# A change to a kernel

A Trainium2 kernel in raw Bass. Each change is traced through the code before it is run; then its result is given, and at the end why.

## The inputs

From the reference program:

~~~python
kernel_name = 'mk_recurrent_d1_jaxref_r8_281d79'
~~~

The reference program's inputs, by name, type and shape:

~~~text
L0_attn_x: float32 [16, 256, 128]
L0_attn_Wq: float32 [128, 128]
L0_attn_Aq: float32 [128, 8]
L0_attn_Bq: float32 [8, 128]
L0_attn_Wk: float32 [128, 128]
L0_attn_Ak: float32 [128, 8]
L0_attn_Bk: float32 [8, 128]
L0_attn_Wv: float32 [128, 128]
L0_attn_Av: float32 [128, 8]
L0_attn_Bv: float32 [8, 128]
L0_attn_Wp: float32 [128, 128]
L0_ffn_W1: float32 [8, 128, 512]
L0_ffn_b1: float32 [8, 512]
L0_ffn_W2: float32 [8, 512, 128]
L0_ffn_b2: float32 [8, 128]
L0_ffn_Wr: float32 [128, 8]
L0_ffn_br: float32 [8]
~~~

## The kernel

This version passes the check below. Parts that the changes do not touch are left out, as marked.

~~~python
from contextlib import ExitStack
import numpy as np
import concourse.bass as bass
import concourse.mybir as mybir
F32 = mybir.dt.float32
BF16 = mybir.dt.bfloat16
I32 = mybir.dt.int32
U32 = mybir.dt.uint32
ALU = mybir.AluOpType
ACT = mybir.ActivationFunctionType
AX = mybir.AxisListType
P = 128
NB, T, D = 16, 256, 128
NT = NB * T // P
H, DH = 16, 8
NP = H // 2
BLK = 64
NBLK = T // BLK
RANK = 8
LORA_SCALE = 16 / RANK
E, HID = 8, 512
VL = BLK
NC_H = HID // P
W2, NB1, CROW = HID, HID + NC_H * D, HID + NC_H * D + NC_H
WB = CROW + D
SLOT_TILES = (NB * T + E * (P - 1)) // P
ROW, ROW_TOKEN = D + 16, D
SLOT_ROWS = (SLOT_TILES + 3) // 4 * 4
ROWS_PER_P = SLOT_ROWS
EPS = 1e-5
LN_GROUPS = (slice(0, 4), slice(4, 8), slice(8, NT))
NEG = -1e30
PLACES_BOTH = ((2,), (5,), ())
PLACES_Q = ((0, 1), (3,), (4,))
PLACES_K = ((3, 4), (0,), (1,))
COPIES = [len(both) + len(q) + len(k) for both, q, k in zip(PLACES_BOTH, PLACES_Q, PLACES_K)]
PART_BUFS = 4
ROW_STEP = 8
CONST_SLOT, MAX_SLOT = 6, 7
FIRST_MAX, MAX_STEP = ROW_STEP + MAX_SLOT, 2 * ROW_STEP
MAX_PARTS = 4
HALF = 64
STACKS = 4
XT = ((0, 1), (1, 2)) + tuple((b, b + 2) for b in range(2, NB, 2))
NX = len(XT)
XT_OF = {b: m for m, (b0, b1) in enumerate(XT) for b in range(b0, b1)}
NORM_VEC, NORM_ACT = (0, 1), (2, 4, 5)
NORM_POOL = tuple(n for n in range(NT) if n not in NORM_VEC + NORM_ACT)
UNITS = ([(3, (p, p + 1)) for p in range(0, NP, 2)] + [(2, (p, p + 1)) for p in range(0, NP, 2)]
         + [(1, tuple(range(p, p + 4))) for p in (0, 4)] + [(0, tuple(range(NP)))])
NU = len(UNITS)
GROUPS = ((0, 1), (2, 3), (4, 5), (6, 7), (8, 9), (10,))
NG = len(GROUPS)
BURSTS = ((0, 1, 2, 3), (4, 5, 6, 7), (8, 9, 10))
NPV = len(BURSTS)
BURST_OF = {u: n for n, units in enumerate(BURSTS) for u in units}
BURST_AT = {2: (0, 0), 4: (0, 1), 0: (1, 2)}
PROBS = 8
AHEAD = 4
TURN_O, PROJECT, TURN_MAX, TURN_BACK, VALUES_OF, OUT = 1, 1, 2, 3, 3, 4
FIRST_SCATTER = NG + 2
FIRST_TILE = FIRST_SCATTER + NT + 3
TURNS = list(range(FIRST_TILE, FIRST_TILE + SLOT_TILES))
PLACES = [divmod(g, NG) for g in TURNS + [TURNS[-1] + 1]]
TILES_AT = {place: (t,) for t, place in enumerate(PLACES)}
SCATTER_AT = {divmod(FIRST_SCATTER + n, NG): n for n in range(NT)}
QUADS = (SLOT_TILES + 3) // 4
ROWS_PLACE = divmod(FIRST_TILE - 1, NG)
TURN_AT = {PLACES[max(4 * q - 2, 0)]: q for q in range(1, QUADS)} | {ROWS_PLACE: 0}
ROWS_AT = {PLACES[4 * q - 6]: q for q in range(2, QUADS)}
ZERO_CHUNKS = 5
CLEAR_AT = {(0, 0): 0, (0, 1): 1, (0, 2): 2, (0, 4): 3, (0, 5): 4}
EXPERT_AT = {(1 + e // 2, 4 + e % 2): e for e in range(E)}
K_ON_ACT = 2
CROW_AT = (5, 1)
CROW_SPREAD_AT = (5, 2)
XT_AT = {(0, g): (2 * g + 3, 2 * g + 4) for g in range((NX - 3) // 2)}
LOGITS_AT = {(0, g + 1): ms for (_, g), ms in XT_AT.items()}
CHOOSE_AT, COUNT_AT, RANK_AT = (0, 4), (0, 5), (1, 0)
CHUNK = 4
CHUNKS = NT // CHUNK
FIRST_LOAD = TURNS[-1] + 3
LOAD_AT = {divmod(FIRST_LOAD + c, NG): c for c in range(CHUNKS)}
GATE_AT = {divmod(FIRST_LOAD + 2 + c, NG): c for c in range(CHUNKS)}
PRODUCT_AT = {divmod(i * NG + g + 1, NG): c for (i, g), c in GATE_AT.items()}
GATED_AT = {max(divmod(i * NG + g + 1, NG), (2 * c + 3, 0)): c for (i, g), c in PRODUCT_AT.items() if c < CHUNKS - 1}
POOL_ADDS = 4
STORE_AT = {divmod(i * NG + g + 2, NG): c for (i, g), c in GATED_AT.items()}
def bank_uses():
    vec, act = [], []
# ... lines 91 to 104 left out
    for i in range(NB):
        for g, units in enumerate(GROUPS):
# ... lines 107 to 125 left out
                act.append(("counts",))
            if (i, g) == RANK_AT:
                vec.append(("rank",))
            if (i, g) == CROW_AT:
                vec.append(("crow",))
            if (i, g) == CROW_SPREAD_AT:
                vec += [("crow", 0), ("crow", 1)]
# ... lines 133 to 142 left out
VEC, ACTS = bank_uses()
def program(nc, x, w_dense, lora, br, b1, w_experts, const_f32, const_bf16, const_rows, zero_rows, out):
    x_tiles = x.rearrange("b (j p) d -> p (b j) d", p=P)
    out_tiles = out.rearrange("b (j p) d -> p (b j) d", p=P)
    xs_dram = nc.dram_tensor("sorted_rows", [SLOT_ROWS * P, ROW], F32).ap()
    y_dram = nc.dram_tensor("expert_rows", [(NT + SLOT_ROWS) * P, D], F32).ap()
    y_tiles = y_dram[0:NT * P].rearrange("(n p) d -> p n d", p=P)
    const_bf16, const_rows, zero_rows = (a.bitcast(BF16) for a in (const_bf16, const_rows, zero_rows))
    ctx = ExitStack()
    with ctx:
        def sb(name, shape, dt=F32):
            return ctx.enter_context(nc.sbuf_tensor(name, shape, dt))
        def sem(name):
            return ctx.enter_context(nc.semaphore(name))
        banks = [ctx.enter_context(nc.psum_tensor(f"bank{i}", [P, 512], F32)) for i in range(8)]
        vec_bank, act_bank, pv_bank = banks[0:4], banks[4:7], banks[7]
        cf = sb("cf", [P, 2 * P + 64 + NT + ROWS_PER_P])
        ident_f = cf[:, 0:P]
        ones_f = cf[:, P:2 * P]
        iota8 = cf[:, 2 * P:2 * P + 8]
        iota_tile = cf[0:1, 2 * P + 8:2 * P + 8 + SLOT_TILES]
        of_half = cf[:, 2 * P + 50:2 * P + 52]
        token_ids = cf[:, 2 * P + 64:2 * P + 64 + NT]
        spare_ids = cf[:, 2 * P + 64 + NT:]
        cb = sb("cb", [P, 2 * BLK + 2 * P + 2 * (NT + 1) * E + 2], BF16)
        mask_qk = cb[:, 0:BLK]
        mask_kq = cb[:, BLK:2 * BLK]
# ... lines 170 to 185 left out
        b1_cols = sb("b1_cols", [P, E, NC_H, E])
        zeros = sb("zeros", [P, D])
        x_all = sb("x_all", [P, NT, D])
        rows_all = sb("rows_all", [P, NT, ROW])
        xn_all = rows_all[:, :, 0:D]
        xnT_all = sb("xnT_all", [P, NB, T])
        s_all = xnT_all[:, :, :].rearrange("p b (j d) -> p (b j) d", d=D)
        stats = sb("stats", [P, NT, 6])
# ... lines 194 to 197 left out
        logits = sb("logits", [P, NT, E])
        onehot_b = sb("onehot_b", [P, NT, E], BF16)
        tile_counts = sb("tile_counts", [P, 2, P], BF16)
        r32 = sb("r32", [P, 4, NT])
        r8 = sb("r8", [P, 8, E])
        r8i = sb("r8i", [P, 2, E], I32)
        slot_of = sb("slot_of", [P, NT], U32)
        te_cmp = sb("te_cmp", [1, SLOT_TILES, E])
        te_f = sb("te_f", [1, 2, SLOT_TILES])
        tile_expert = sb("tile_expert", [1, SLOT_TILES], I32)
# ... lines 208 to 221 left out
        w_all = sb("w_all", [P, E, WB])
        w_slots = sb("w_slots", [P, 3, WB])
        w_slot = [w_slots[:, r] for r in range(3)]
        xs_slot = sb("xs_slot", [P, 2, 4, ROW])
        token_of = sb("token_of", [P, SLOT_ROWS], U32)
        xsT_slot = sb("xsT_slot", [P, 2, 4, P])
        crow_diag = hT[0:E, :, :, :].rearrange("p r c k -> p (r c k)").rearrange("p (e d) -> p e d", e=E)
        clear_src = w_all[:, :, :].rearrange("p e f -> p (e f)")[:, 0:ROWS_PER_P * ROW].rearrange("p (r d) -> p r d", d=ROW)
        rt = xs_slot[:, :, :, :].rearrange("p r j d -> p (r j d)")[:, 0:3 * NT * E].rearrange("p (c n) -> p c n", c=3)
        y_slot = sb("y_slot", [P, 3, D])
        y_tok = xn_all
        gate_e = [w_slot[r][:, 0:CHUNK * D].rearrange("p (j d) -> p j d", d=D) for r in range(2)]
        names = """x_in0 x_in1 x_in2 x_in3 x_in4 dense_in ident_in masks_in biases_in zero_src zero_rows_src zeros_out lora_ps w_eff_done experts_in
            var_done std_done nmr_done dve_seq xn_vec xn_pool xn_act lg_done part1_done part2_done part3_done
            q1_out0 q1_out1 q1_out2 q1_out3 q2_out0 q2_out1 q2_out2 q2_out3 q3_out0 q3_out1 q3_out2 q3_out3 nmax_zero max_zeroed0 max_zeroed1
            const_rows_in vd_zero vd_one onehot_done counts_done slots_done tile_expert_done scattered row_pads ids_done spare_src tokens_kept
            max_in0 max_in1 nmax1 nmax_r nmax2 nmax3
            v_half_done pv_ps oT_done rz_done b1_done b1_cols_done crow_diag_done
            w_done xs_in0 xs_in1 y_out0 y_out1 y_out2
            gathered0 gathered1 gathered2 gathered3 gathered4 gathered5 gathered6 gathered7 tanh_done gate_done gated_done
            added added_vec last_done stored""".split()
        S = {n: sem(n) for n in names}
        vec_full, vec_empty = ([sem(f"vec_{n}{k}") for k in range(4)] for n in ("full", "empty"))
        act_full, act_empty = ([sem(f"act_{n}{k}") for k in range(3)] for n in ("full", "empty"))
        def wait(eng, name, value):
            if value > 0:
                eng.wait_ge(S[name], value)
# ... lines 249 to 251 left out
        def wait_vec_full(eng, *key):
            k, use = VEC[key]
            eng.wait_ge(vec_full[k], use + 1)
            return vec_bank[k], vec_empty[k]
        def wait_act_full(eng, *key):
            k, use = ACTS[key]
            eng.wait_ge(act_full[k], use + 1)
            return act_bank[k], act_empty[k]
        def wait_vec_emptied(eng, *key):
            k, use = VEC[key]
            eng.wait_ge(vec_empty[k], use + 1)
        def wait_act_emptied(eng, *key):
            k, use = ACTS[key]
            eng.wait_ge(act_empty[k], use + 1)
        def store_q(eng, b, part):
            eng.wait_ge(S[f"part{part + 1}_done"], b + 1)
            for c in PLACES_Q[part]:
                eng.dma_start(q_all[c::ROW_STEP, b % STACKS], parts[:, b % PART_BUFS, part, 0]).then_inc(S[f"q{part + 1}_out{b % PART_BUFS}"], 16)
        def store_k(eng, b, part):
            eng.wait_ge(S[f"part{part + 1}_done"], b + 1)
            for c in PLACES_K[part]:
                eng.dma_start(k_all[c::ROW_STEP, b % STACKS], parts[:, b % PART_BUFS, part, 1]).then_inc(S[f"q{part + 1}_out{b % PART_BUFS}"], 16)
        block = ctx.enter_context(nc.Block())
        @block.sync
        def _(sp):
# ... lines 277 to 285 left out
            def clear_max_rows(b):
                wait_act_emptied(sp, "scores", b - STACKS, NU - 1)
                sp.dma_start(q_all[FIRST_MAX::MAX_STEP, b % STACKS], zero_rows.rearrange("x (p t) -> x p t", p=NP)).then_inc(S[f"max_zeroed{b % 2}"], 16)
            def store_both(b, part):
                sp.wait_ge(S[f"part{part + 1}_done"], b + 1)
                for c in PLACES_BOTH[part]:
                    sp.dma_start(qk_all[c::ROW_STEP, b % STACKS].rearrange("x p s t -> x p (s t)"),
                                 parts[:, b % PART_BUFS, part].rearrange("p s t -> p (s t)")).then_inc(S[f"q{part + 1}_out{b % PART_BUFS}"], 16)
            def load_max_rows(b):
                wait_act_emptied(sp, "nmax", b)
                sp.dma_start(q_all[FIRST_MAX::MAX_STEP, b % STACKS], nmaxT[b % 2][:, :]).then_inc(S[f"max_in{b % 2}"], 16)
            def clear_rows(c):
                if c == 0:
                    sp.wait_ge(S["zero_rows_src"], 1)
                rows = ROWS_PER_P // ZERO_CHUNKS
                sp.dma_start(xs_dram.rearrange("(p n r) d -> p n (r d)", p=P, n=ZERO_CHUNKS)[:, c],
                             clear_src[:, c * rows:(c + 1) * rows].rearrange("p r d -> p (r d)")).then_inc(S["zeros_out"], 16)
            for b in range(AHEAD):
                for part in range(3):
                    store_both(b, part)
# ... lines 306 to 308 left out
            load_max_rows(0)
            def load_expert(e):
                sp.dma_start(w_all[:, e, 0:NB1], w_experts[e]).then_inc(S["experts_in"], 16)
            def load_rows(q):
                tiles = min(4, SLOT_TILES - 4 * q)
                if q == 0:
                    sp.wait_ge(S["scattered"], 16 * NT)
                if q >= 2:
                    k, use = ACTS["rows", q - 2]
                    sp.wait_ge(act_full[k], use + 1)
                    sp.wait_ge(S["tokens_kept"], q - 1)
                sp.dma_start(xs_slot[:, q % 2, 0:tiles, :],
                             xs_dram[4 * q * P:(4 * q + tiles) * P].rearrange("(j p) d -> p j d", p=P)).then_inc(S[f"xs_in{q % 2}"], 16)
            def load_y(c):
                if c == 0:
                    for r in range(3):
                        sp.wait_ge(S[f"y_out{r}"], 16 * (SLOT_TILES // 3))
                tiles = slice(CHUNK * c, CHUNK * (c + 1))
                sp.dma_start(y_tok[:, tiles, :], y_tiles[:, tiles, :]).then_inc(S[f"gathered{c}"], 16)
# ... lines 328 to 334 left out
            for i in range(NB):
                for g in range(NG):
# ... lines 337 to 346 left out
                        if i > 0 and i + 3 < NB:
                            store_q(sp, i + 3, 2)
                            store_k(sp, i + 3, 2)
                    if (i, g) in CLEAR_AT:
                        clear_rows(CLEAR_AT[i, g])
                    if (i, g) in EXPERT_AT:
                        if EXPERT_AT[i, g] == 0:
                            sp.wait_ge(S["zeros_out"], 16 * ZERO_CHUNKS)
                        load_expert(EXPERT_AT[i, g])
                    if (i, g) == ROWS_PLACE:
                        load_rows(0)
                        load_rows(1)
                    if (i, g) in ROWS_AT:
                        load_rows(ROWS_AT[i, g])
                    if (i, g) in LOAD_AT:
                        load_y(LOAD_AT[i, g])
                    if (i, g) in STORE_AT:
# ... lines 364 to 373 left out
        def _(pool):
            pool.memset(zeros[:, :], 0.0).then_inc(S["zero_src"], 1)
            for r in range(2):
                pool.memset(v_diag[r][:, :, :, :], 0.0).then_inc(S["vd_zero"], 1)
            for r in range(2):
                pool.memset(nmax[r][:, :, :, :], 0.0).then_inc(S["nmax_zero"], 1)
            pool.memset(rows_all[:, :, D:], 0.0).then_inc(S["row_pads"], 1)
            pool.wait_ge(S["vd_zero"], 2)
            pool.wait_ge(S["ident_in"], 16)
            for r in range(2):
                pool.tensor_copy(v_halves[r][:, :, :, DH], of_half.unsqueeze(1).to_broadcast([P, NBLK * NP, 2])).then_inc(S["vd_one"], 1)
            pool.wait_ge(S["row_pads"], 1)
            pool.tensor_copy(rows_all[:, :, ROW_TOKEN].bitcast(U32), token_ids).then_inc(S["ids_done"], 1)
            def clear_rows():
                pool.memset(clear_src, 0.0).then_inc(S["spare_src"], 1)
                pool.wait_ge(S["spare_src"], 1)
                pool.tensor_copy(clear_src[:, :, ROW_TOKEN].bitcast(U32), spare_ids).then_inc(S["zero_rows_src"], 1)
            def third_part(b):
                r = b % PART_BUFS
                wait(pool, f"q3_out{r}", 16 * COPIES[2] * (b // PART_BUFS))
                pool.wait_ge(S["part2_done"], b + 1)
                pool.tensor_tensor(parts[:, r, 2], rem[:, b % 2], parts[:, r, 1], ALU.subtract).then_inc(S["part3_done"], 1)
            def normalise(n):
                pool.tensor_scalar(xn_all[:, n, :], x_all[:, n, :], rstd[:, n:n + 1], nmr[:, n:n + 1], ALU.mult, ALU.add).then_inc(S["xn_pool"], 1)
            def scatter(n):
                pool.indirect_dma_start(xs_dram[:, :], bass.IndirectOffsetOnAxis(slot_of[:, n:n + 1], axis=0),
                                        rows_all[:, n, :], None).then_inc(S["scattered"], 16)
            def keep_tokens(q):
                pool.wait_ge(S[f"xs_in{q % 2}"], 16 * (q // 2 + 1))
                tiles = min(4, SLOT_TILES - 4 * q)
                pool.tensor_copy(token_of[:, 4 * q:4 * q + tiles], xs_slot[:, q % 2, 0:tiles, ROW_TOKEN].bitcast(U32)).then_inc(S["tokens_kept"], 1)
            def scatter_y(t):
                wait_vec_emptied(pool, "y", t)
                pool.wait_ge(S["tokens_kept"], t // 4 + 1)
                pool.indirect_dma_start(y_dram[:, :], bass.IndirectOffsetOnAxis(token_of[:, t:t + 1], axis=0),
                                        y_slot[:, t % 3, :], None).then_inc(S[f"y_out{t % 3}"], 16)
            def add_x(c):
                pool.wait_ge(S["gated_done"], c + 1)
                tiles = slice(CHUNK * c, CHUNK * (c + 1))
                pool.tensor_tensor(y_tok[:, tiles, :], y_tok[:, tiles, :], x_all[:, tiles, :], ALU.add).then_inc(S["added"], 1)
            pool.wait_ge(S["nmr_done"], 1)
            normalise(3)
            clear_rows()
            third_part(0)
            pool.wait_ge(S["nmr_done"], 2)
            normalise(6)
# ... lines 420 to 425 left out
                normalise(n)
            for i in range(NB):
                for g, units in enumerate(GROUPS):
                    if (i, g) in SCATTER_AT:
                        n = SCATTER_AT[i, g]
                        if n == 0:
                            pool.wait_ge(S["ids_done"], 1)
                            pool.wait_ge(S["slots_done"], 1)
                            pool.wait_ge(S["zeros_out"], 16 * ZERO_CHUNKS)
                            pool.wait_ge(S["xn_vec"], len(NORM_VEC))
                            pool.wait_ge(S["xn_pool"], len(NORM_POOL))
                            pool.wait_ge(S["xn_act"], len(NORM_ACT))
                        wait_act_full(pool, "scores", i, units[0])
                        scatter(n)
                    if g == PROJECT + 1 and i + AHEAD < NB:
                        third_part(i + AHEAD)
                    if (i, g) in TURN_AT:
                        keep_tokens(TURN_AT[i, g])
                    for t in TILES_AT.get((i, g), ()):
                        if t > 0:
                            scatter_y(t - 1)
# ... lines 447 to 449 left out
        def _(act):
            act.dma_start(lora_sb, lora).then_inc(S["dense_in"], 16)
            act.dma_start(dense[:, :], w_dense).then_inc(S["dense_in"], 16)
            act.wait_ge(S["zero_src"], 1)
            act.activation(ln[:, 7, 0:1], zeros[:, 0:1], ACT.Sqrt)
            def load_const_rows(j):
                act.dma_start(qk_all[CONST_SLOT + j::ROW_STEP].rearrange("x b p s t -> x b (p s t)"),
                              const_rows[j].unsqueeze(1).to_broadcast([P // ROW_STEP, STACKS, 2 * NP * T])).then_inc(S["const_rows_in"], 16)
            load_const_rows(0)
            def deviation(group):
# ... lines 460 to 462 left out
            def normalise(n):
                act.wait_ge(S["nmr_done"], 1 if n < 4 else 2)
                act.activation(xn_all[:, n, :], x_all[:, n, :], ACT.Identity, bias=nmr[:, n:n + 1], scale=rstd[:, n:n + 1]).then_inc(S["xn_act"], 1)
            def keep_xT(m):
                b0, b1 = XT[m]
                bank, emptied = wait_act_full(act, "xT", m)
                act.activation(xnT_all[:, b0:b1, :].rearrange("p b t -> p (b t)"), bank[:, 0:(b1 - b0) * T], ACT.Copy).then_inc(emptied, 1)
# ... lines 470 to 539 left out
            def turn_rows(q):
                bank, emptied = wait_act_full(act, "rows", q)
                tiles = min(4, SLOT_TILES - 4 * q)
                act.activation(xsT_slot[:, q % 2, 0:tiles, :].rearrange("p j k -> p (j k)"), bank[:, 0:tiles * P], ACT.Copy).then_inc(emptied, 1)
            def copy_weights(t):
                e = act.value_load(tile_expert[0:1, t:t + 1], min_val=0, max_val=E - 1)
                if t >= 3:
                    wait_vec_emptied(act, "y", t - 3)
                act.activation(w_slot[t % 3], w_all[:, bass.ds(e, 1), :].rearrange("p o f -> p (o f)"), ACT.Copy).then_inc(S["w_done"], 1)
# ... lines 549 to 553 left out
            for i in range(NB):
                for g, units in enumerate(GROUPS):
# ... lines 556 to 577 left out
                    if (i, g) == ROWS_PLACE:
                        act.wait_ge(S["tile_expert_done"], 1)
                        act.wait_ge(S["b1_done"], 1)
                        act.wait_ge(S["experts_in"], 16 * E)
                        for h in range(2):
                            wait_vec_emptied(act, "crow", h)
                        copy_weights(0)
                    for m in XT_AT.get((i, g), ()):
                        keep_xT(m)
                    if (i, g) == COUNT_AT:
# ... lines 588 to 598 left out
        def _(dve):
            seq = [0]
            def then(ins):
                seq[0] += 1
                ins.then_inc(S["dve_seq"], 1)
                dve.wait_ge(S["dve_seq"], seq[0])
# ... lines 605 to 626 left out
            def normalise(n):
                dve.tensor_scalar(xn_all[:, n, :], x_all[:, n, :], rstd[:, n:n + 1], nmr[:, n:n + 1], ALU.mult, ALU.add).then_inc(S["xn_vec"], 1)
# ... lines 629 to 645 left out
            dve.tensor_scalar(w_eff[:, 0, :], w_eff[:, 0, :], float(DH) ** -0.5, None, ALU.mult).then_inc(S["w_eff_done"], 1)
# ... lines 647 to 694 left out
                dve.tensor_tensor(onehot_b[:, :, :], iota3, r32[:, 1, :].unsqueeze(2).to_broadcast(shape), ALU.is_equal).then_inc(S["onehot_done"], 1)
# ... lines 696 to 705 left out
            def token_slots():
                bank, emptied = wait_vec_full(dve, "rank")
                dve.tensor_tensor(m3[1], bank[:, 0:NT * E].rearrange("p (n e) -> p n e", e=E),
                                  r8[:, 4, :].unsqueeze(1).to_broadcast(shape), ALU.add).then_inc(emptied, 1)
                wait_vec_emptied(dve, "rank")
                then(dve.tensor_tensor(m3[2], m3[1], onehot_b[:, :, :], ALU.mult))
                then(dve.tensor_reduce(r32[:, 3, :], m3[2], AX.X, ALU.add))
                dve.tensor_copy(slot_of[:, :], r32[:, 3, :]).then_inc(S["slots_done"], 1)
            def tile_experts():
                te_shape = [1, SLOT_TILES, E]
                then(dve.tensor_tensor(te_cmp[:, :, :], iota_tile.unsqueeze(2).to_broadcast(te_shape),
                                       r8[0:1, 2, :].unsqueeze(1).to_broadcast(te_shape), ALU.is_ge))
                then(dve.tensor_reduce(te_f[:, 0, :], te_cmp[:, :, :], AX.X, ALU.add))
                then(dve.tensor_scalar(te_f[:, 1, :], te_f[:, 0, :], float(E - 1), None, ALU.min))
                dve.tensor_copy(tile_expert[:, :], te_f[:, 1, :]).then_inc(S["tile_expert_done"], 1)
            def bias_columns():
                dve.wait_ge(S["biases_in"], 32)
                dve.tensor_scalar(w_all[:, :, NB1:CROW], b1_sb[:, :, :], -1.0, None, ALU.mult).then_inc(S["b1_done"], 1)
                then(dve.tensor_scalar(b1_cols[:, :, :, :], b1_sb[:, :, :].unsqueeze(3).to_broadcast([P, E, NC_H, E]), 0.0, None, ALU.max))
                flat = b1_cols[:, :, :, :].rearrange("p e c k -> p (e c k)")
                for c in range(NC_H):
                    dve.tensor_copy(flat[:, c * E::NC_H * E + 1][:, 0:E], b1_sb[:, :, c]).then_inc(S["b1_cols_done"], 1)
# ... lines 728 to 765 left out
            def crow_to_diag():
                bank, emptied = wait_vec_full(dve, "crow")
                dve.tensor_tensor(crow_diag, bank[0:E, 0:D].unsqueeze(1).to_broadcast([E, E, D]),
                                  ident_f[0:E, 0:E].unsqueeze(2).to_broadcast([E, E, D]), ALU.mult).then_inc(emptied, 1)
# ... lines 770 to 780 left out
            def add_x(c, tiles):
                dve.wait_ge(S["gated_done"], c + 1)
                dve.tensor_tensor(y_tok[:, tiles, :], y_tok[:, tiles, :], x_all[:, tiles, :], ALU.add).then_inc(S["added_vec"], 1)
            for i in range(NB):
                for g, units in enumerate(GROUPS):
# ... lines 786 to 800 left out
                    if (i, g) == RANK_AT:
                        segments()
                        token_slots()
                    if (i, g) == (2, 1):
                        tile_experts()
                    if (i, g) == (2, 3):
                        bias_columns()
                    if (i, g) == CROW_AT:
                        crow_to_diag()
                    if (i, g) == CROW_SPREAD_AT:
# ... lines 811 to 836 left out
        def _(pe):
            def begin_vec(*key):
                k, use = VEC[key]
                if use > 0:
                    pe.wait_ge(vec_empty[k], use)
                return vec_bank[k], vec_full[k]
            def begin_act(*key):
                k, use = ACTS[key]
                if use > 0:
                    pe.wait_ge(act_empty[k], use)
                return act_bank[k], act_full[k]
# ... lines 848 to 859 left out
                for sem_name, tiles in (("xn_vec", NORM_VEC), ("xn_act", NORM_ACT), ("xn_pool", NORM_POOL)):
# ... lines 861 to 890 left out
            def count_tiles():
                pe.wait_ge(S["onehot_done"], 1)
                bank, full = begin_act("counts")
                oh = onehot_b[:, :, :].rearrange("p n e -> p (n e)")
                for h in range(2):
                    last = pe.matmul(bank[:, h:h + 1], oh[:, h * P:(h + 1) * P], one_b, start=(h == 0), stop=True, skip_group_check=True)
                last.then_inc(full, 1)
            def rank():
                wait_act_emptied(pe, "counts")
                bank, full = begin_vec("rank")
                pe.matmul(bank[:, 0:NT * E], before_b, onehot_b[:, :, :].rearrange("p n e -> p (n e)"), start=True, stop=False,
                          skip_group_check=True)
                for h in range(2):
                    for c0, c1 in ((0, NT * E), (NT * E, (NT + 1) * E)):
                        last = pe.matmul(bank[:, c0:c1], tile_counts[:, h, :], later_b[:, h, c0:c1], start=False, stop=(h == 1), skip_group_check=True)
                last.then_inc(full, 1)
            def stack_ready(b):
                for part in range(3):
                    pe.wait_ge(S[f"q{part + 1}_out{b % PART_BUFS}"], 16 * COPIES[part] * (b // PART_BUFS + 1))
                if b >= STACKS:
                    pe.wait_ge(S[f"max_zeroed{b % 2}"], 16 * ((b - STACKS) // 2 + 1))
# ... lines 912 to 1006 left out
                                     start=(j == 0), stop=True, skip_group_check=True)
                last.then_inc(full, 1)
            def turn_rows(q):
                pe.wait_ge(S[f"xs_in{q % 2}"], 16 * (q // 2 + 1))
                bank, full = begin_act("rows", q)
                for j in range(min(4, SLOT_TILES - 4 * q)):
                    last = pe.transpose(bank[:, j * P:(j + 1) * P], xs_slot[:, q % 2, j, 0:D], ident_f)
                last.then_inc(full, 1)
            def hidden(t):
                pe.wait_ge(S["w_done"], t + 1)
                wait_act_emptied(pe, "rows", t // 4)
                bank, full = begin_vec("hidden", t)
                for c in range(NC_H):
# ... lines 1020 to 1029 left out
            def constant_rows():
                pe.wait_ge(S["experts_in"], 16 * E)
                pe.wait_ge(S["b1_cols_done"], NC_H)
                bank, full = begin_vec("crow")
                for e in range(E):
                    for c in range(NC_H):
                        pe.matmul(bank[0:E, 0:D], b1_cols[:, e, c, :], w_all[:, e, W2 + c * D:W2 + (c + 1) * D], start=(e == 0 and c == 0), stop=False)
                pe.matmul(bank[0:E, 0:D], ones_f[0:E, 0:E], b2_sb, start=False, stop=True).then_inc(full, 1)
# ... lines 1038 to 1064 left out
            for i in range(NB):
                for g, units in enumerate(GROUPS):
# ... lines 1067 to 1089 left out
                        count_tiles()
                    if (i, g) == RANK_AT:
                        rank()
                    if (i, g) == CROW_AT:
                        constant_rows()
                    if (i, g) == CROW_SPREAD_AT:
                        spread_rows(0)
# ... lines 1097 to 1108 left out
def shape_constants():
    def bf16_bits(a):
        u = np.asarray(a, np.float32).view(np.uint32)
        return ((u + 0x7fff + ((u >> 16) & 1)) >> 16).astype(np.uint16)
    def value(bits):
        return (bits.astype(np.uint32) << 16).view(np.float32)
    f = np.zeros((P, 2 * P + 64 + NT + ROWS_PER_P), np.float32)
    f[:, 0:P] = np.eye(P)
    f[:, P:2 * P] = 1.0
    f[:, 2 * P:2 * P + E] = np.arange(E) - E
    f[:, 2 * P + 8:2 * P + 8 + SLOT_TILES] = np.arange(SLOT_TILES)
    f[0:BLK, 2 * P + 50] = 1
    f[BLK:, 2 * P + 51] = 1
    f[:, 2 * P + 64:2 * P + 64 + NT] = np.arange(P)[:, None] + P * np.arange(NT)
    f[:, 2 * P + 64 + NT:] = NT * P + np.arange(P * ROWS_PER_P).reshape(P, ROWS_PER_P)
    i, j = np.arange(P)[:, None] % BLK, np.arange(BLK)[None, :]
    n, m = np.arange(P)[:, None], np.arange(P)[None, :]
    rows, columns = np.arange(NT * E)[:, None], np.arange((NT + 1) * E)[None, :]
# ... lines 1127 to 1142 left out
    rows = np.stack([a.reshape(2, 2 * DH, NP, T) for a in (q, k)], axis=3).reshape(2, 2 * DH, 2 * NP * T)
    return f, bf16_bits(b), bf16_bits(rows)
def kernel(L0_attn_x, L0_attn_Wq, L0_attn_Aq, L0_attn_Bq, L0_attn_Wk, L0_attn_Ak, L0_attn_Bk, L0_attn_Wv, L0_attn_Av,
# ... lines 1146 to 1169 left out
    args = [nc.dram_tensor(n, a.shape, mybir.dt.from_np(a.dtype), kind="ExternalInput").ap() for n, a in arrays.items()]
    out = nc.dram_tensor("out", (NB, T, D), F32, kind="ExternalOutput").ap()
# ... lines 1172 to 1175 left out
~~~

## The check

Each version is built for the chip and then run in the instruction-level simulator with its race detector on. The run must end, and the outputs must be finite and agree with the reference within bounds. A version can fail by a data race, a semaphore race, a deadlock, NaN or inf, wrong values, a read of memory that it has not written, or a refusal by the build. The simulator fills memory that was never written with NaN and refuses most reads of bytes that still belong to an earlier tile. The race detector takes semaphore waits and drains, with what follows from them, as order. Queue order serves between TensorE's matmuls and transposes, except in the row-tile case below; on another engine it does not order a compute instruction's write after an earlier compute instruction's read, whatever the distance. It also counts as data races, when nothing orders them, two engines on one PSUM bank and 32-partition quadrant, reads included; two matmuls from different row tiles of one tiling mode into one bank and quadrant; and two Pool instructions in which different Q7 cores both read or both write the same 16 partitions, the cores being counted from each operand's start partition. A wait on an engine's compute instruction covers its earlier compute instructions. Most reads of SBUF or PSUM bytes last written under another tensor's name are refused, padding included.

## Change 1, to the kernel above

~~~diff
--- before.py
+++ after.py
@@ -24,9 +24,7 @@
 W2, NB1, CROW = HID, HID + NC_H * D, HID + NC_H * D + NC_H
 WB = CROW + D
 SLOT_TILES = (NB * T + E * (P - 1)) // P
-ROW, ROW_TOKEN = D + 16, D
 SLOT_ROWS = (SLOT_TILES + 3) // 4 * 4
-ROWS_PER_P = SLOT_ROWS
 EPS = 1e-5
 LN_GROUPS = (slice(0, 4), slice(4, 8), slice(8, NT))
 NEG = -1e30
@@ -58,28 +56,31 @@
 PROBS = 8
 AHEAD = 4
 TURN_O, PROJECT, TURN_MAX, TURN_BACK, VALUES_OF, OUT = 1, 1, 2, 3, 3, 4
-FIRST_SCATTER = NG + 2
-FIRST_TILE = FIRST_SCATTER + NT + 3
-TURNS = list(range(FIRST_TILE, FIRST_TILE + SLOT_TILES))
-PLACES = [divmod(g, NG) for g in TURNS + [TURNS[-1] + 1]]
+ROWS_TURN = 2 * NG + 4
+TILE_OFFSETS = (1, 2, 4, 5)
+TURNS = [ROWS_TURN + t // 4 * NG + TILE_OFFSETS[t % 4] for t in range(SLOT_TILES + 1)]
+PLACES = [divmod(g, NG) for g in TURNS]
 TILES_AT = {place: (t,) for t, place in enumerate(PLACES)}
-SCATTER_AT = {divmod(FIRST_SCATTER + n, NG): n for n in range(NT)}
 QUADS = (SLOT_TILES + 3) // 4
-ROWS_PLACE = divmod(FIRST_TILE - 1, NG)
-TURN_AT = {PLACES[max(4 * q - 2, 0)]: q for q in range(1, QUADS)} | {ROWS_PLACE: 0}
-ROWS_AT = {PLACES[4 * q - 6]: q for q in range(2, QUADS)}
-ZERO_CHUNKS = 5
-CLEAR_AT = {(0, 0): 0, (0, 1): 1, (0, 2): 2, (0, 4): 3, (0, 5): 4}
-EXPERT_AT = {(1 + e // 2, 4 + e % 2): e for e in range(E)}
+ROWS_PLACE = divmod(ROWS_TURN, NG)
+TURN_AT = {PLACES[4 * q - 2]: q for q in range(1, QUADS)} | {ROWS_PLACE: 0}
+FETCH_AT = {divmod(ROWS_TURN - 3, NG): (0, 1), divmod(ROWS_TURN - 2, NG): (2, 3)}
+FETCH_AT |= {divmod(ROWS_TURN - 1 + j, NG): (4 + j,) for j in range(4)}
+FETCH_AT |= {PLACES[t - 8]: (t,) for t in range(8, SLOT_TILES)}
+EXPERT_AT = {(0, g): g for g in range(NG)} | {(1, 1): 6, (1, 2): 7}
+KEEP_ROWS_AT = {(0, 3): 0, (0, 4): 1, (0, 5): 2, (1, 4): 3}
 K_ON_ACT = 2
-CROW_AT = (5, 1)
-CROW_SPREAD_AT = (5, 2)
+CROW_AT = (2, 2)
+CROW_SPREAD_AT = (2, 3)
 XT_AT = {(0, g): (2 * g + 3, 2 * g + 4) for g in range((NX - 3) // 2)}
 LOGITS_AT = {(0, g + 1): ms for (_, g), ms in XT_AT.items()}
 CHOOSE_AT, COUNT_AT, RANK_AT = (0, 4), (0, 5), (1, 0)
+HOT_AT = {(1, 1): "high", (1, 2): 0, (1, 3): 1, (1, 4): "ids"}
+HOT_VEC, HOT_POOL = (0, 1), (2, 3)
+IDS_AT = (1, 5)
 CHUNK = 4
 CHUNKS = NT // CHUNK
-FIRST_LOAD = TURNS[-1] + 3
+FIRST_LOAD = TURNS[-1] + 2
 LOAD_AT = {divmod(FIRST_LOAD + c, NG): c for c in range(CHUNKS)}
 GATE_AT = {divmod(FIRST_LOAD + 2 + c, NG): c for c in range(CHUNKS)}
 PRODUCT_AT = {divmod(i * NG + g + 1, NG): c for (i, g), c in GATE_AT.items()}
@@ -126,6 +127,8 @@
                 act.append(("counts",))
             if (i, g) == RANK_AT:
                 vec.append(("rank",))
+            if (i, g) == IDS_AT:
+                vec.append(("ids",))
             if (i, g) == CROW_AT:
                 vec.append(("crow",))
             if (i, g) == CROW_SPREAD_AT:
@@ -144,7 +147,8 @@
 def program(nc, x, w_dense, lora, br, b1, w_experts, const_f32, const_bf16, const_rows, zero_rows, out):
     x_tiles = x.rearrange("b (j p) d -> p (b j) d", p=P)
     out_tiles = out.rearrange("b (j p) d -> p (b j) d", p=P)
-    xs_dram = nc.dram_tensor("sorted_rows", [SLOT_ROWS * P, ROW], F32).ap()
+    xn_dram = nc.dram_tensor("normalised_rows", [NT * P, D], F32).ap()
+    xn_tiles = xn_dram.rearrange("(n p) d -> p n d", p=P)
     y_dram = nc.dram_tensor("expert_rows", [(NT + SLOT_ROWS) * P, D], F32).ap()
     y_tiles = y_dram[0:NT * P].rearrange("(n p) d -> p n d", p=P)
     const_bf16, const_rows, zero_rows = (a.bitcast(BF16) for a in (const_bf16, const_rows, zero_rows))
@@ -156,14 +160,17 @@
             return ctx.enter_context(nc.semaphore(name))
         banks = [ctx.enter_context(nc.psum_tensor(f"bank{i}", [P, 512], F32)) for i in range(8)]
         vec_bank, act_bank, pv_bank = banks[0:4], banks[4:7], banks[7]
-        cf = sb("cf", [P, 2 * P + 64 + NT + ROWS_PER_P])
+        cf = sb("cf", [P, 3 * P + 64 + NT + SLOT_ROWS])
         ident_f = cf[:, 0:P]
         ones_f = cf[:, P:2 * P]
         iota8 = cf[:, 2 * P:2 * P + 8]
         iota_tile = cf[0:1, 2 * P + 8:2 * P + 8 + SLOT_TILES]
         of_half = cf[:, 2 * P + 50:2 * P + 52]
-        token_ids = cf[:, 2 * P + 64:2 * P + 64 + NT]
-        spare_ids = cf[:, 2 * P + 64 + NT:]
+        iota_slot = cf[:, 2 * P + 8:2 * P + 8 + SLOT_ROWS]
+        place1 = cf[:, 2 * P + 52:2 * P + 53]
+        tile_ids = cf[:, 2 * P + 64:2 * P + 64 + NT]
+        spare_ids = cf[:, 2 * P + 64 + NT:2 * P + 64 + NT + SLOT_ROWS]
+        iota_row = cf[:, 2 * P + 64 + NT + SLOT_ROWS:]
         cb = sb("cb", [P, 2 * BLK + 2 * P + 2 * (NT + 1) * E + 2], BF16)
         mask_qk = cb[:, 0:BLK]
         mask_kq = cb[:, BLK:2 * BLK]
@@ -186,8 +193,7 @@
         b1_cols = sb("b1_cols", [P, E, NC_H, E])
         zeros = sb("zeros", [P, D])
         x_all = sb("x_all", [P, NT, D])
-        rows_all = sb("rows_all", [P, NT, ROW])
-        xn_all = rows_all[:, :, 0:D]
+        xn_all = sb("xn_all", [P, NT, D])
         xnT_all = sb("xnT_all", [P, NB, T])
         s_all = xnT_all[:, :, :].rearrange("p b (j d) -> p (b j) d", d=D)
         stats = sb("stats", [P, NT, 6])
@@ -198,10 +204,11 @@
         logits = sb("logits", [P, NT, E])
         onehot_b = sb("onehot_b", [P, NT, E], BF16)
         tile_counts = sb("tile_counts", [P, 2, P], BF16)
-        r32 = sb("r32", [P, 4, NT])
+        r32 = sb("r32", [P, 6, NT])
+        r32i = sb("r32i", [P, 2, NT], I32)
+        r40 = sb("r40", [P, 2, SLOT_ROWS])
         r8 = sb("r8", [P, 8, E])
         r8i = sb("r8i", [P, 2, E], I32)
-        slot_of = sb("slot_of", [P, NT], U32)
         te_cmp = sb("te_cmp", [1, SLOT_TILES, E])
         te_f = sb("te_f", [1, 2, SLOT_TILES])
         tile_expert = sb("tile_expert", [1, SLOT_TILES], I32)
@@ -222,19 +229,22 @@
         w_all = sb("w_all", [P, E, WB])
         w_slots = sb("w_slots", [P, 3, WB])
         w_slot = [w_slots[:, r] for r in range(3)]
-        xs_slot = sb("xs_slot", [P, 2, 4, ROW])
+        xs_slot = sb("xs_slot", [P, 2, 4, D])
+        from_row = sb("from_row", [P, SLOT_ROWS], U32)
         token_of = sb("token_of", [P, SLOT_ROWS], U32)
         xsT_slot = sb("xsT_slot", [P, 2, 4, P])
         crow_diag = hT[0:E, :, :, :].rearrange("p r c k -> p (r c k)").rearrange("p (e d) -> p e d", e=E)
-        clear_src = w_all[:, :, :].rearrange("p e f -> p (e f)")[:, 0:ROWS_PER_P * ROW].rearrange("p (r d) -> p r d", d=ROW)
+        w_flat = w_slots[:, :, :].rearrange("p r f -> p (r f)")
+        row_hot = w_flat[:, 0:NT * P // 2].bitcast(BF16).rearrange("p (n m) -> p n m", m=P)
+        tile_hot = w_flat[:, NT * P // 2:NT * P // 2 + NT * SLOT_ROWS].bitcast(BF16).rearrange("p (n c h) -> p n c h", c=2, h=SLOT_ROWS)
         rt = xs_slot[:, :, :, :].rearrange("p r j d -> p (r j d)")[:, 0:3 * NT * E].rearrange("p (c n) -> p c n", c=3)
         y_slot = sb("y_slot", [P, 3, D])
         y_tok = xn_all
         gate_e = [w_slot[r][:, 0:CHUNK * D].rearrange("p (j d) -> p j d", d=D) for r in range(2)]
-        names = """x_in0 x_in1 x_in2 x_in3 x_in4 dense_in ident_in masks_in biases_in zero_src zero_rows_src zeros_out lora_ps w_eff_done experts_in
+        names = """x_in0 x_in1 x_in2 x_in3 x_in4 dense_in ident_in masks_in biases_in zero_src lora_ps w_eff_done experts_in
             var_done std_done nmr_done dve_seq xn_vec xn_pool xn_act lg_done part1_done part2_done part3_done
             q1_out0 q1_out1 q1_out2 q1_out3 q2_out0 q2_out1 q2_out2 q2_out3 q3_out0 q3_out1 q3_out2 q3_out3 nmax_zero max_zeroed0 max_zeroed1
-            const_rows_in vd_zero vd_one onehot_done counts_done slots_done tile_expert_done scattered row_pads ids_done spare_src tokens_kept
+            const_rows_in vd_zero vd_one onehot_done slots_done tile_hot_done row_hot_vec row_hot_pool rows_done tokens_done rows_kept tile_expert_done
             max_in0 max_in1 nmax1 nmax_r nmax2 nmax3
             v_half_done pv_ps oT_done rz_done b1_done b1_cols_done crow_diag_done
             w_done xs_in0 xs_in1 y_out0 y_out1 y_out2
@@ -294,12 +304,12 @@
             def load_max_rows(b):
                 wait_act_emptied(sp, "nmax", b)
                 sp.dma_start(q_all[FIRST_MAX::MAX_STEP, b % STACKS], nmaxT[b % 2][:, :]).then_inc(S[f"max_in{b % 2}"], 16)
-            def clear_rows(c):
+            def keep_rows(c):
                 if c == 0:
-                    sp.wait_ge(S["zero_rows_src"], 1)
-                rows = ROWS_PER_P // ZERO_CHUNKS
-                sp.dma_start(xs_dram.rearrange("(p n r) d -> p n (r d)", p=P, n=ZERO_CHUNKS)[:, c],
-                             clear_src[:, c * rows:(c + 1) * rows].rearrange("p r d -> p (r d)")).then_inc(S["zeros_out"], 16)
+                    sp.wait_ge(S["xn_vec"], len(NORM_VEC))
+                    sp.wait_ge(S["xn_act"], len(NORM_ACT))
+                sp.wait_ge(S["xn_pool"], len([n for n in NORM_POOL if n < 8 * (c + 1)]))
+                sp.dma_start(xn_tiles[:, 8 * c:8 * (c + 1), :], xn_all[:, 8 * c:8 * (c + 1), :]).then_inc(S["rows_kept"], 16)
             for b in range(AHEAD):
                 for part in range(3):
                     store_both(b, part)
@@ -309,16 +319,6 @@
             load_max_rows(0)
             def load_expert(e):
                 sp.dma_start(w_all[:, e, 0:NB1], w_experts[e]).then_inc(S["experts_in"], 16)
-            def load_rows(q):
-                tiles = min(4, SLOT_TILES - 4 * q)
-                if q == 0:
-                    sp.wait_ge(S["scattered"], 16 * NT)
-                if q >= 2:
-                    k, use = ACTS["rows", q - 2]
-                    sp.wait_ge(act_full[k], use + 1)
-                    sp.wait_ge(S["tokens_kept"], q - 1)
-                sp.dma_start(xs_slot[:, q % 2, 0:tiles, :],
-                             xs_dram[4 * q * P:(4 * q + tiles) * P].rearrange("(j p) d -> p j d", p=P)).then_inc(S[f"xs_in{q % 2}"], 16)
             def load_y(c):
                 if c == 0:
                     for r in range(3):
@@ -347,17 +347,10 @@
                         if i > 0 and i + 3 < NB:
                             store_q(sp, i + 3, 2)
                             store_k(sp, i + 3, 2)
-                    if (i, g) in CLEAR_AT:
-                        clear_rows(CLEAR_AT[i, g])
                     if (i, g) in EXPERT_AT:
-                        if EXPERT_AT[i, g] == 0:
-                            sp.wait_ge(S["zeros_out"], 16 * ZERO_CHUNKS)
                         load_expert(EXPERT_AT[i, g])
-                    if (i, g) == ROWS_PLACE:
-                        load_rows(0)
-                        load_rows(1)
-                    if (i, g) in ROWS_AT:
-                        load_rows(ROWS_AT[i, g])
+                    if (i, g) in KEEP_ROWS_AT:
+                        keep_rows(KEEP_ROWS_AT[i, g])
                     if (i, g) in LOAD_AT:
                         load_y(LOAD_AT[i, g])
                     if (i, g) in STORE_AT:
@@ -377,17 +370,10 @@
                 pool.memset(v_diag[r][:, :, :, :], 0.0).then_inc(S["vd_zero"], 1)
             for r in range(2):
                 pool.memset(nmax[r][:, :, :, :], 0.0).then_inc(S["nmax_zero"], 1)
-            pool.memset(rows_all[:, :, D:], 0.0).then_inc(S["row_pads"], 1)
             pool.wait_ge(S["vd_zero"], 2)
             pool.wait_ge(S["ident_in"], 16)
             for r in range(2):
                 pool.tensor_copy(v_halves[r][:, :, :, DH], of_half.unsqueeze(1).to_broadcast([P, NBLK * NP, 2])).then_inc(S["vd_one"], 1)
-            pool.wait_ge(S["row_pads"], 1)
-            pool.tensor_copy(rows_all[:, :, ROW_TOKEN].bitcast(U32), token_ids).then_inc(S["ids_done"], 1)
-            def clear_rows():
-                pool.memset(clear_src, 0.0).then_inc(S["spare_src"], 1)
-                pool.wait_ge(S["spare_src"], 1)
-                pool.tensor_copy(clear_src[:, :, ROW_TOKEN].bitcast(U32), spare_ids).then_inc(S["zero_rows_src"], 1)
             def third_part(b):
                 r = b % PART_BUFS
                 wait(pool, f"q3_out{r}", 16 * COPIES[2] * (b // PART_BUFS))
@@ -395,16 +381,22 @@
                 pool.tensor_tensor(parts[:, r, 2], rem[:, b % 2], parts[:, r, 1], ALU.subtract).then_inc(S["part3_done"], 1)
             def normalise(n):
                 pool.tensor_scalar(xn_all[:, n, :], x_all[:, n, :], rstd[:, n:n + 1], nmr[:, n:n + 1], ALU.mult, ALU.add).then_inc(S["xn_pool"], 1)
-            def scatter(n):
-                pool.indirect_dma_start(xs_dram[:, :], bass.IndirectOffsetOnAxis(slot_of[:, n:n + 1], axis=0),
-                                        rows_all[:, n, :], None).then_inc(S["scattered"], 16)
-            def keep_tokens(q):
-                pool.wait_ge(S[f"xs_in{q % 2}"], 16 * (q // 2 + 1))
-                tiles = min(4, SLOT_TILES - 4 * q)
-                pool.tensor_copy(token_of[:, 4 * q:4 * q + tiles], xs_slot[:, q % 2, 0:tiles, ROW_TOKEN].bitcast(U32)).then_inc(S["tokens_kept"], 1)
+            def row_onehot(c):
+                for n in range(8 * c, 8 * (c + 1)):
+                    pool.tensor_scalar(row_hot[:, n, :], iota_row, r32[:, 5, n:n + 1], None, ALU.is_equal).then_inc(S["row_hot_pool"], 1)
+            def fetch_rows(t):
+                q = t // 4
+                if t == 0:
+                    pool.wait_ge(S["rows_done"], 1)
+                    pool.wait_ge(S["rows_kept"], 16 * 4)
+                if q >= 2:
+                    wait_act_full(pool, "rows", q - 2)
+                pool.indirect_dma_start(xs_slot[:, q % 2, t % 4, :], None, xn_dram[:, :],
+                                        bass.IndirectOffsetOnAxis(from_row[:, t:t + 1], axis=0)).then_inc(S[f"xs_in{q % 2}"], 16)
             def scatter_y(t):
                 wait_vec_emptied(pool, "y", t)
-                pool.wait_ge(S["tokens_kept"], t // 4 + 1)
+                if t == 0:
+                    pool.wait_ge(S["tokens_done"], 1)
                 pool.indirect_dma_start(y_dram[:, :], bass.IndirectOffsetOnAxis(token_of[:, t:t + 1], axis=0),
                                         y_slot[:, t % 3, :], None).then_inc(S[f"y_out{t % 3}"], 16)
             def add_x(c):
@@ -413,7 +405,6 @@
                 pool.tensor_tensor(y_tok[:, tiles, :], y_tok[:, tiles, :], x_all[:, tiles, :], ALU.add).then_inc(S["added"], 1)
             pool.wait_ge(S["nmr_done"], 1)
             normalise(3)
-            clear_rows()
             third_part(0)
             pool.wait_ge(S["nmr_done"], 2)
             normalise(6)
@@ -426,21 +417,15 @@
                 normalise(n)
             for i in range(NB):
                 for g, units in enumerate(GROUPS):
-                    if (i, g) in SCATTER_AT:
-                        n = SCATTER_AT[i, g]
-                        if n == 0:
-                            pool.wait_ge(S["ids_done"], 1)
-                            pool.wait_ge(S["slots_done"], 1)
-                            pool.wait_ge(S["zeros_out"], 16 * ZERO_CHUNKS)
-                            pool.wait_ge(S["xn_vec"], len(NORM_VEC))
-                            pool.wait_ge(S["xn_pool"], len(NORM_POOL))
-                            pool.wait_ge(S["xn_act"], len(NORM_ACT))
-                        wait_act_full(pool, "scores", i, units[0])
-                        scatter(n)
                     if g == PROJECT + 1 and i + AHEAD < NB:
                         third_part(i + AHEAD)
-                    if (i, g) in TURN_AT:
-                        keep_tokens(TURN_AT[i, g])
+                    if (i, g) == (1, 1):
+                        pool.wait_ge(S["slots_done"], 1)
+                        for c in HOT_POOL:
+                            row_onehot(c)
+                    for t in FETCH_AT.get((i, g), ()):
+                        wait_act_full(pool, "scores", i, units[t % 4 // 2 % len(units)])
+                        fetch_rows(t)
                     for t in TILES_AT.get((i, g), ()):
                         if t > 0:
                             scatter_y(t - 1)
@@ -581,6 +566,7 @@
                         act.wait_ge(S["experts_in"], 16 * E)
                         for h in range(2):
                             wait_vec_emptied(act, "crow", h)
+                        wait_vec_full(act, "ids")
                         copy_weights(0)
                     for m in XT_AT.get((i, g), ()):
                         keep_xT(m)
@@ -710,7 +696,30 @@
                 wait_vec_emptied(dve, "rank")
                 then(dve.tensor_tensor(m3[2], m3[1], onehot_b[:, :, :], ALU.mult))
                 then(dve.tensor_reduce(r32[:, 3, :], m3[2], AX.X, ALU.add))
-                dve.tensor_copy(slot_of[:, :], r32[:, 3, :]).then_inc(S["slots_done"], 1)
+                then(dve.tensor_copy(r32i[:, 0, :], r32[:, 3, :]))
+                then(dve.tensor_scalar(r32i[:, 1, :], r32i[:, 0, :], P.bit_length() - 1, None, ALU.arith_shift_right))
+                then(dve.tensor_copy(r32[:, 4, :], r32i[:, 1, :]))
+                dve.scalar_tensor_tensor(r32[:, 5, :], r32[:, 4, :], -float(P), r32[:, 3, :], ALU.mult, ALU.add).then_inc(S["slots_done"], 1)
+            def tile_onehot():
+                hot = [P, NT, SLOT_ROWS]
+                then(dve.tensor_tensor(tile_hot[:, :, 0, :], iota_slot.unsqueeze(1).to_broadcast(hot),
+                                       r32[:, 4, :].unsqueeze(2).to_broadcast(hot), ALU.is_equal))
+            def tile_numbers():
+                then(dve.tensor_tensor(tile_hot[:, :, 1, :], tile_hot[:, :, 0, :], tile_ids.unsqueeze(2).to_broadcast([P, NT, SLOT_ROWS]), ALU.mult))
+                dve.tensor_scalar(tile_hot[:, :, 0, :], tile_hot[:, :, 0, :], place1, None, ALU.mult).then_inc(S["tile_hot_done"], 1)
+            def row_onehot(c):
+                dve.wait_ge(S["slots_done"], 1)
+                tiles = slice(8 * c, 8 * (c + 1))
+                dve.tensor_tensor(row_hot[:, tiles, :], iota_row.unsqueeze(1).to_broadcast([P, 8, P]),
+                                  r32[:, 5, tiles].unsqueeze(2).to_broadcast([P, 8, P]), ALU.is_equal).then_inc(S["row_hot_vec"], 1)
+            def keep_ids():
+                bank, emptied = wait_vec_full(dve, "ids")
+                then(dve.tensor_copy(r40[:, 0, :], bank[:, 0:SLOT_ROWS]))
+                dve.scalar_tensor_tensor(r40[:, 1, :], bank[:, SLOT_ROWS:2 * SLOT_ROWS], float(P), r40[:, 0, :], ALU.mult, ALU.add).then_inc(emptied, 1)
+                wait_vec_emptied(dve, "ids")
+                dve.tensor_scalar(from_row[:, :], r40[:, 1, :], -1.0, 0.0, ALU.add, ALU.max).then_inc(S["rows_done"], 1)
+                then(dve.scalar_tensor_tensor(r40[:, 0, :], r40[:, 1, :], 0.0, spare_ids, ALU.is_equal, ALU.mult))
+                dve.scalar_tensor_tensor(token_of[:, :], r40[:, 1, :], -1.0, r40[:, 0, :], ALU.add, ALU.add).then_inc(S["tokens_done"], 1)
             def tile_experts():
                 te_shape = [1, SLOT_TILES, E]
                 then(dve.tensor_tensor(te_cmp[:, :, :], iota_tile.unsqueeze(2).to_broadcast(te_shape),
@@ -801,10 +810,19 @@
                     if (i, g) == RANK_AT:
                         segments()
                         token_slots()
-                    if (i, g) == (2, 1):
+                    if (i, g) == (0, 2):
+                        bias_columns()
+                    if (i, g) in HOT_AT:
+                        if HOT_AT[i, g] == "high":
+                            tile_onehot()
+                        elif HOT_AT[i, g] == "ids":
+                            tile_numbers()
+                        else:
+                            row_onehot(HOT_AT[i, g])
+                    if (i, g) == IDS_AT:
+                        keep_ids()
+                    if (i, g) == (2, 0):
                         tile_experts()
-                    if (i, g) == (2, 3):
-                        bias_columns()
                     if (i, g) == CROW_AT:
                         crow_to_diag()
                     if (i, g) == CROW_SPREAD_AT:
@@ -903,6 +921,17 @@
                 for h in range(2):
                     for c0, c1 in ((0, NT * E), (NT * E, (NT + 1) * E)):
                         last = pe.matmul(bank[:, c0:c1], tile_counts[:, h, :], later_b[:, h, c0:c1], start=False, stop=(h == 1), skip_group_check=True)
+                last.then_inc(full, 1)
+            def slot_tokens():
+                pe.wait_ge(S["tile_hot_done"], 1)
+                bank, full = begin_vec("ids")
+                for n in range(NT):
+                    if n // 8 in HOT_VEC:
+                        pe.wait_ge(S["row_hot_vec"], n // 8 + 1)
+                    else:
+                        pe.wait_ge(S["row_hot_pool"], n + 1 - 8 * len(HOT_VEC))
+                    last = pe.matmul(bank[:, 0:2 * SLOT_ROWS], row_hot[:, n, :], tile_hot[:, n].rearrange("p c h -> p (c h)"),
+                                     start=(n == 0), stop=(n == NT - 1))
                 last.then_inc(full, 1)
             def stack_ready(b):
                 for part in range(3):
@@ -1090,6 +1119,8 @@
                         count_tiles()
                     if (i, g) == RANK_AT:
                         rank()
+                    if (i, g) == IDS_AT:
+                        slot_tokens()
                     if (i, g) == CROW_AT:
                         constant_rows()
                     if (i, g) == CROW_SPREAD_AT:
@@ -1112,15 +1143,17 @@
         return ((u + 0x7fff + ((u >> 16) & 1)) >> 16).astype(np.uint16)
     def value(bits):
         return (bits.astype(np.uint32) << 16).view(np.float32)
-    f = np.zeros((P, 2 * P + 64 + NT + ROWS_PER_P), np.float32)
+    f = np.zeros((P, 3 * P + 64 + NT + SLOT_ROWS), np.float32)
     f[:, 0:P] = np.eye(P)
     f[:, P:2 * P] = 1.0
     f[:, 2 * P:2 * P + E] = np.arange(E) - E
-    f[:, 2 * P + 8:2 * P + 8 + SLOT_TILES] = np.arange(SLOT_TILES)
+    f[:, 2 * P + 8:2 * P + 8 + SLOT_ROWS] = np.arange(SLOT_ROWS)
+    f[:, 2 * P + 52] = np.arange(P) + 1
     f[0:BLK, 2 * P + 50] = 1
     f[BLK:, 2 * P + 51] = 1
-    f[:, 2 * P + 64:2 * P + 64 + NT] = np.arange(P)[:, None] + P * np.arange(NT)
-    f[:, 2 * P + 64 + NT:] = NT * P + np.arange(P * ROWS_PER_P).reshape(P, ROWS_PER_P)
+    f[:, 2 * P + 64:2 * P + 64 + NT] = np.arange(NT)
+    f[:, 2 * P + 64 + NT:2 * P + 64 + NT + SLOT_ROWS] = NT * P + 1 + np.arange(P * SLOT_ROWS).reshape(P, SLOT_ROWS)
+    f[:, 2 * P + 64 + NT + SLOT_ROWS:] = np.arange(P)
     i, j = np.arange(P)[:, None] % BLK, np.arange(BLK)[None, :]
     n, m = np.arange(P)[:, None], np.arange(P)[None, :]
     rows, columns = np.arange(NT * E)[:, None], np.arange((NT + 1) * E)[None, :]
~~~

### Trace

1. The diff in order.
- Constants: ROW and ROWS_PER_P go. ROWS_TURN = 16, TILE_OFFSETS, FETCH_AT, KEEP_ROWS_AT, HOT_AT and IDS_AT are added, and the expert and crow places move earlier.
- `bank_uses`: one `ids` use among the vec banks.
- DRAM: `sorted_rows` is replaced by `normalised_rows` [4096, 128].
- SBUF: `cf` is laid out anew. `xn_all` is its own tensor. `r32` has 6 rows. `r32i`, `r40` and `from_row` are new. `xs_slot` is [P, 2, 4, 128]. `row_hot` and `tile_hot` are views of `w_slots`.
- Semaphores: `rows_kept`, `rows_done`, `tokens_done`, `tile_hot_done`, `row_hot_vec` and `row_hot_pool` come in; the clearing, scatter and token-keeping ones go.
- SP: `keep_rows` replaces `clear_rows` and `load_rows`.
- Pool: `row_onehot` and `fetch_rows` (a gather per tile on `xs_in{q%2}`) replace `scatter` and `keep_tokens`.
- ACT: a wait on `ids` before `copy_weights(0)`.
- DVE: row and tile split, one-hots, `keep_ids`, earlier bias columns.
- PE: `slot_tokens`.
- Constants array: new columns.

2. Sizes. SLOT_TILES = (4096 + 1016)//128 = 39 and SLOT_ROWS = 40. WB = 512 + 512 + 4 + 128 = 1156, so `w_flat` holds 3468 fp32. `row_hot` takes 32*128/2 = 2048 and `tile_hot` takes 32*40 = 1280, together 3328. As bf16 the latter is 2560 = 32*2*40. Both views fit. `rt` needs 768 fp32 and `xs_slot` now has 1024. In `cf`, `iota_slot` covers offsets 8 to 47, `of_half` 50 and 51, `place1` 52, `tile_ids` 64 to 95, spare 96 to 135, then 128 columns of `iota_row`. The array has that same layout and width.

3. Arithmetic of the ids. `P.bit_length() - 1` = 7, so r32 row 4 is slot >> 7 and row 5 is slot - 128*row 4. The matmul gives, at partition m and column h, p+1 in the first 40 columns and n in the next 40, for the single token in that slot. Values up to 128 and 31 are exact in bf16. `keep_ids` forms 128*n + p + 1, and `from_row` is that minus 1, held at 0 from below. For an empty slot the spare constant 4097+k less 1 gives 4096+k, inside the 9216 rows of `y_dram`. The values are right.

4. Is there a hazard inside `keep_ids`? The second instruction reads r40 row 0 and increments `emptied`; `wait_vec_emptied(dve, "ids")` follows, before row 0 is rewritten. The last read of row 0 comes after `then`. `scalar_tensor_tensor` takes one PSUM tensor and one SBUF tensor, which VectorE allows. This closes.

5. One-hots. Pool waits `slots_done` before reading r32 row 5. Its 16 increments match PE's `n + 1 - 16`, from 1 to 16. DVE's two increments match `n // 8 + 1`. `tile_hot_done` comes after a `then`, and its completion covers the earlier instructions. The fp32 matmul destination is 80 columns of one bank. ACT's `wait_vec_full(act, "ids")` comes before `copy_weights(0)` overwrites `w_slots`, and PE's waits carry the writers. This closes.

6. `keep_rows(c)`: NORM_POOL below 8 is (3, 6, 7), count 3; SP also waits for all VectorE and ScalarE tiles. Pool waits `rows_kept` for 64, the whole of four DMAs. `from_row` is covered by `rows_done`. The later overwrite of `xn_all` by `load_y` follows all `y_out` counts, so the gathers are long finished.

7. Do the moved places make a cycle? PE at (1,5) waits DVE's (1,4) work and Pool's (1,1) work; `slots_done` comes from DVE at (1,0). Crow at (2,2) and its spread at (2,3) precede ACT's wait at (2,4). The printed lines show no cycle. The bodies of `segments`, `crow_keep`, `keep_y` and parts of `bank_uses` are left out and are not judged.

8. The gathers. FETCH_AT gives tiles 0, 1 at (2,1), 2, 3 at (2,2), 4 at (2,3), 5 at (2,4), 6 at (2,5), 7 at (3,0), and 8 also at PLACES[0] = (2,5). Each call ends in `.then_inc(S[f"xs_in{q % 2}"], 16)`. Quad 0 therefore adds 64 to `xs_in0`, where the old `load_rows(0)` added 16 for all four tiles.

9. Was the reader adjusted? `turn_rows(q)` on PE still has `pe.wait_ge(S[f"xs_in{q % 2}"], 16 * (q // 2 + 1))`. The last PE body hunk adds 11 lines, moving the shift from 18 to 29, and the next hunk header is 1090 to 1119, again 29. No hunk changes `turn_rows`.

10. Numbers. `turn_rows(0)` at (2,4) waits `xs_in0 >= 16` and transposes tiles 0 to 3. Tiles 0 to 3 are four gathers on one semaphore, total 64, issued by Pool with only `wait_act_full(pool, "scores", ...)` between them. Those waits concern score matmuls and not an earlier gather. Value 16 can come from tile 0, from tile 1, or from a mixture of partial counts. The Trainium skill's DMA page says that two DMAs in flight sharing one semaphore can fill each other's count, and that DMAs of one queue are not ordered in completion. So different increments can meet this wait.

11. Consequence for data. The wait does not cover tiles 1 to 3 in `xs_slot[:, 0, 1:4]`, and PE reads them unordered. For q = 2 the wait is 32, already reached by quad 0's 64, so this wait itself gives tiles 8 to 11 no order after their gathers. For q = 1, `xs_in1 >= 16` at PLACES[2] covers at most one of tiles 4 to 7. Does another wait close it? `begin_act("rows", q)` waits only for bank emptying. Nothing does for quad 0. A data race exists as well on every schedule, even if the bytes happen to arrive in time.

12. Could fetching quad 2 early overwrite quad 0? `wait_act_full(pool, "rows", 0)` closes that on PE's read side.

13. Weighing. Arithmetic, space and the one-hot handshakes hold. The fault is the stale count in `turn_rows`. At `turn_rows(0)` the first thing met is the wait for 16 out of 64 from four mutually unordered gathers, a semaphore race; the unordered reads of `xs_slot` come right behind it as a data race. The wait precedes the reads, so a semaphore race is forecast, with the data race the close second.

Verdict before the run: it fails with a semaphore race (chance of passing: 3 in 100).

### Result

The version failed with a semaphore race.

~~~text
SemaphoreRace: PE (I-5103) waits for semaphore $165 xs_in0 >= 16, which can be met by Pool (I-518) (incremented it to 16) and also by Pool (I-533) (incremented it to 64): on hardware the wait may pass after either.
~~~

## Trying a fix

Steps 8 to 11 found it: `turn_rows(0)` waits for `xs_in0 >= 16`, while I-518 raises it to 16 and I-533 to 64. All a quad's gathers must be counted. `FETCH_AT` also loses tiles 6 and 7: tiles 8 and 9 overwrite keys (2, 5) and (3, 0).

~~~diff
--- before.py
+++ after.py
@@ -66,5 +66,5 @@
 TURN_AT = {PLACES[4 * q - 2]: q for q in range(1, QUADS)} | {ROWS_PLACE: 0}
 FETCH_AT = {divmod(ROWS_TURN - 3, NG): (0, 1), divmod(ROWS_TURN - 2, NG): (2, 3)}
-FETCH_AT |= {divmod(ROWS_TURN - 1 + j, NG): (4 + j,) for j in range(4)}
+FETCH_AT |= {divmod(ROWS_TURN - 1 + j, NG): (4 + 2 * j, 5 + 2 * j) for j in range(2)}
 FETCH_AT |= {PLACES[t - 8]: (t,) for t in range(8, SLOT_TILES)}
 EXPERT_AT = {(0, g): g for g in range(NG)} | {(1, 1): 6, (1, 2): 7}
@@ -1037,5 +1037,5 @@
                 last.then_inc(full, 1)
             def turn_rows(q):
-                pe.wait_ge(S[f"xs_in{q % 2}"], 16 * (q // 2 + 1))
+                pe.wait_ge(S[f"xs_in{q % 2}"], 16 * (4 * (q // 2) + min(4, SLOT_TILES - 4 * q)))
                 bank, full = begin_act("rows", q)
                 for j in range(min(4, SLOT_TILES - 4 * q)):
~~~

`turn_rows(0)` now needs 64 and `turn_rows(9)` needs 256 + 48 = 304, the exact totals. Quad q + 2 is gathered only after `rows` q is full, so its increments follow the counted wait. Tiles 4 to 7 go to (2, 3) and (2, 4), ahead of their turn at (3, 2), and no key collides. The remaining risk lies in left-out bank order or in a fault elsewhere that the first message hid. Chance of passing: 85 in 100.

The patched version passed the check.

The run confirms the two hunks together; neither was run alone, and the patched version was not run on a chip. The patch cures the fault: PE waits for every gather of a quad, and tiles 6 and 7 are now gathered. The order is one wait per quad, as in the passing kernel, and no transpose of a quad starts before all its gathers have landed. Tiles 5 to 7 are issued at an earlier step than the change meant.

## Why change 1 failed

The message shows the rule: an increment that a wait does not count, and that could meet the wait in place of one that it counts, must be ordered after that wait, or after the increments that it counts. Here the wait counts 16 of quad 0's 64, and the other gathers' increments are ordered after neither. In the passing kernel `load_rows` moved a quad with one DMA of 16, and for q >= 2 it waited for `act_full` and `tokens_kept` first. The reader kept that count when the quad became several gathers.

A second rule decides the fault that the message does not report: `|=` on a dictionary replaces the value of a key that is already there. With the count mended alone, `turn_rows(1)` would wait for 64 while tiles 4 and 5 bring only 32. The gathers of quad 3 wait for `rows` 1 and so could not supply the rest: a deadlock by the code, not run.

A chip could be harmed too (not run). The DMA page of the Trainium skill says that DMAs in flight on one semaphore can fill each other's count and that queue order does not order their completion. PE could transpose stale rows.

The trace in hindsight. Steps 8 to 10 decided it. Step 8 was false in one part: `PLACES[0]` is (2,5) and `PLACES[1]` is (3,0), so `FETCH_AT |= {PLACES[t - 8]: (t,) for t in range(8, SLOT_TILES)}` replaces tile 6 by 8 and tile 7 by 9 instead of adding to them. The trace missed that further fault, and step 11 wrongly counts tiles 6 and 7 among quad 1's gathers. Step 10 overlooked `third_part(6)`, which Pool runs at (2,2) before tile 2 with waits on `q3_out2` and `part2_done`; these order no gather either, so the forecast stands. Step 6 called the gathers finished before `load_y` overwrites `xn_all`; the gathers read `xn_dram`, not `xn_all`, so PE's `xs_in` counts do not bear on that overwrite. Recounts agree: 3328 of 3468 fp32 in `w_flat`, and a wait of 32 at q = 2, which quad 0's 64 already exceeds. The second fault in step 11, unordered reads of `xs_slot`, follows from the same count but is not in the message; the patched version lacks it, since each quad's wait counts all its gathers. The patched version's pass also supports the handshakes closed in steps 4 to 7, in the simulator only. Step 7 left `segments`, `crow_keep`, `keep_y` and parts of `bank_uses` unjudged.

To carry over. When one DMA per group becomes several on the same semaphore, recount every wait on it. If a consumer must know that a particular transfer landed, check that no other transfer in flight can supply that count. When a schedule is merged from several tables, check that their keys do not meet.
